# Software pipelining of the block loop: value weighing and output of block n-1 moved into block n, and the last value_a load split into pieces

A Trainium2 kernel in raw Bass, reviewed for correctness before it was run.

## The reference

~~~python
import numpy as np
import jax
import jax.numpy as jnp
def _softmax(x, axis=-1):
    return jax.nn.softmax(x, axis=axis)
def _gelu(x):
    return jax.nn.gelu(x, approximate=True)
def _silu(x):
    return jax.nn.silu(x)
def _sigmoid(x):
    return jax.nn.sigmoid(x)
def _layernorm(x, axis=-1, eps=1e-05):
    m = jnp.mean(x, axis=axis, keepdims=True)
    v = jnp.var(x, axis=axis, keepdims=True)
    return (x - m) / jnp.sqrt(v + eps)
def _scatter_add(tgt, idx, src, axis=0):
    return tgt.at[idx].add(src)
def _segment_sum(src, seg, n):
    return jax.ops.segment_sum(src, seg, n)
kernel_name = 'mk_rec_standalone_d1_rec_r8_fbc810'
def setup_inputs(seed: int=0):
    np.random.seed(seed)
    _w = jnp.asarray
    def _rec_inputs():
        import jax
        import jax.numpy as jnp
        _rk = jax.random.key(seed)
        r_target_key = -0.00154741 + 1.00114 * jax.random.normal(jax.random.fold_in(_rk, 1), (512, 64), jnp.float32)
        r_item_keys = -0.00010897 + 0.999902 * jax.random.normal(jax.random.fold_in(_rk, 2), (512, 200, 64), jnp.float32)
        r_item_values = 0.000157846 + 1.00013 * jax.random.normal(jax.random.fold_in(_rk, 3), (512, 200, 64), jnp.float32)
        r_mask = jax.random.randint(jax.random.fold_in(_rk, 4), (512, 200), 0, 2, jnp.int32)
        return (r_target_key, r_item_keys, r_item_values, r_mask)
    r_target_key, r_item_keys, r_item_values, r_mask = _rec_inputs()
    def _L0_rec_setup():
        import jax, jax.numpy as jnp
        import numpy as np
        B, L, D = (512, 200, 64)
        key = jax.random.key(seed)
        ks = jax.random.split(key, 7)
        target_key = jax.random.normal(ks[0], (B, D), dtype=jnp.float32)
        item_keys = jax.random.normal(ks[1], (B, L, D), dtype=jnp.float32)
        item_values = jax.random.normal(ks[2], (B, L, D), dtype=jnp.float32)
        mask = jax.random.randint(ks[3], (B, L), 0, 2, dtype=jnp.int32)
        scale = 1.0 / np.sqrt(D)
        W_target = jax.random.uniform(ks[4], (D, D), jnp.float32, -scale, scale)
        W_item = jax.random.uniform(ks[5], (D, D), jnp.float32, -scale, scale)
        W_value = jax.random.uniform(ks[6], (D, D), jnp.float32, -scale, scale)
        return {'target_key': target_key, 'item_keys': item_keys, 'item_values': item_values, 'mask': mask, 'W_target': W_target, 'W_item': W_item, 'W_value': W_value}
    _L0_rec_all = _L0_rec_setup()
    _L0_rec_in = {k: v for k, v in _L0_rec_all.items() if k in ('W_target', 'W_item', 'W_value')}
    del _L0_rec_all
    return {'r_target_key': r_target_key, 'r_item_keys': r_item_keys, 'r_item_values': r_item_values, 'r_mask': r_mask, 'L0_rec_W_target': _L0_rec_in['W_target'], 'L0_rec_W_item': _L0_rec_in['W_item'], 'L0_rec_W_value': _L0_rec_in['W_value']}
def reference(r_target_key, r_item_keys, r_item_values, r_mask, L0_rec_W_target, L0_rec_W_item, L0_rec_W_value):
    import jax
    import jax.numpy as jnp
    def _L0_rec_ref(target_key, item_keys, item_values, mask, W_target, W_item, W_value):
        import jax, jax.numpy as jnp
        import numpy as np
        B, L, D = (512, 200, 64)
        scaler = jnp.float32(D) ** 0.5
        q = target_key @ W_target.T
        k = jnp.einsum('bld,ed->ble', item_keys, W_item)
        v = jnp.einsum('bld,ed->ble', item_values, W_value)
        scores = jnp.einsum('bd,bld->bl', q, k) / scaler
        scores = scores + -100000000.0 * (1.0 - mask.astype(scores.dtype))
        w = jax.nn.softmax(scores, axis=1)
        return jnp.einsum('bl,bld->bd', w, v)
    y = _L0_rec_ref(r_target_key, r_item_keys, r_item_values, r_mask, L0_rec_W_target, L0_rec_W_item, L0_rec_W_value)
    return y
_drawn_inputs = setup_inputs
def setup_inputs(seed=0):
    import zlib
    import numpy as np
    out = dict(_drawn_inputs(seed))
    spreads = {}
    factors = {}
    for name, (base, spread) in spreads.items():
        noise = np.random.default_rng([zlib.crc32(name.encode()), seed]).standard_normal(out[name].shape)
        drawn = base * np.exp(spread * noise) if base else spread * noise
        out[name] = jnp.asarray(drawn.astype(out[name].dtype))
    for name, factor in factors.items():
        out[name] = (out[name] * factor).astype(out[name].dtype)
    return out
~~~

## The kernel before

This version passed the check below.

~~~python
from contextlib import ExitStack
import concourse.bass as bass
from concourse import mybir
ALU = mybir.AluOpType
ACT = mybir.ActivationFunctionType
F32 = mybir.dt.float32
AX_X = mybir.AxisListType.X
P = 128
GRP = 4
GU = P // GRP
NT = 2
QUADS = GU // 4
QUADS_T = QUADS // NT
OCT = 8
OCTS = GU // OCT
OCTS_T = OCTS // NT
PAIRS_T = GU // 2 // NT
FULL = 128
HALF = 64
EIGHTH = 8
REPS = P // EIGHTH
PITCH_Q = GU + 4
PITCH_O = GU + OCT
PITCH_OH = GU + 2 * OCT
PITCH_P = GU + 2
LATE = GU // NT
MASKED = 1.0e8
ROUND = 16
def masked_attention_kernel(nc, first, keys, values_a, values_b, out):
    B, D = out.shape
    L = FULL + HALF + EIGHTH
    NBLK = B // P
    VB = 2 * D
    OB = OCT * D
    QB = 2 * L
    KCOLS = QUADS_T * GRP * QB
    W_TARGET = KCOLS
    W_ITEM = W_TARGET + D
    TARGETS = W_ITEM + D
    W_VALUE = TARGETS + B // 2
    MASK = W_VALUE + D
    FIRST = MASK + NBLK * L
    assert tuple(first.shape) == (P, FIRST)
    assert 2 * D == P and B == 4 * P
    A_HALF = OB
    A_FULL = A_HALF + GRP * OB
    A_COLS = A_FULL + OCTS_T * GRP * OB
    B_FULL = GRP * OB
    B_COLS = B_FULL + OCTS_T * GRP * OB
    CUTS = (0, 5, 7, PAIRS_T)
    out_blocks = out.rearrange("(n u) d -> n u d", u=P)
    with ExitStack() as ctx:
        def sb(name, shape, dt=F32):
            return ctx.enter_context(nc.sbuf_tensor(name, shape, dt))
        def psum(name, shape):
            return ctx.enter_context(nc.psum_tensor(name, shape, F32))
        def sem(name):
            return ctx.enter_context(nc.semaphore(name))
        key_room = sb("key_room", [P, KCOLS + FIRST])
        first_tile = key_room[:, KCOLS:]
        key_slot = (key_room[:, KCOLS:2 * KCOLS], key_room[:, 0:KCOLS])
        w_target = first_tile[:, W_TARGET:W_ITEM]
        w_item = first_tile[:, W_ITEM:TARGETS]
        targets = first_tile[:, TARGETS:W_VALUE]
        w_value_twice = first_tile[:, W_VALUE:MASK]
        mask = first_tile[:, MASK:FIRST].bitcast(mybir.dt.int32)
        value_a = sb("value_a", [P, A_COLS])
        value_b = sb("value_b", [P, B_COLS])
        w_both = sb("w_both", [P, 2 * D])
        mask_bias = sb("mask_bias", [P, NBLK, L])
        ident = sb("ident", [P, P])
        own_parity = sb("own_parity", [P, P // 2, 2])
        own_octet = sb("own_octet", [P, GRP, NT, OCTS_T, OCT])
        place_in_quad = sb("place_in_quad", [P, 4])
        in_pair = sb("in_pair", [P, 2])
        in_octet = sb("in_octet", [P, OCT])
        sta_query = sb("sta_query", [P, GRP, QUADS, PITCH_Q])
        sta_full = sb("sta_full", [P, GRP, OCTS, PITCH_O])
        sta_half = sb("sta_half", [P, GRP, NT, PITCH_OH])
        sta_eighth = sb("sta_eighth", [P, P])
        late_full = sb("late_full", [P, GRP, LATE + PAIRS_T * PITCH_P])
        second_biased = sb("second_biased", [P, L])
        biased = sb("biased", [P, L])
        neg_max = sb("neg_max", [P, 1])
        expd = sb("expd", [P, L])
        half_twice = sb("half_twice", [P, 2, HALF])
        eighth_again = sb("eighth_again", [P, REPS, EIGHTH])
        exp_sum = sb("exp_sum", [P, NBLK])
        inv_sum = sb("inv_sum", [P, NBLK])
        context_slots = sb("context_slots", [P, OCT, D])
        context = sb("context", [P, D])
        context_late = sb("context_late", [P, 2, D])
        context_t = sb("context_t", [P, P])
        result = sb("result", [P, NBLK, D])
        ps_query = [psum(f"ps_query{h}", [P, B // 2]) for h in range(2)]
        ps_scores = psum("ps_scores", [P, 512])
        ps_turn_full = psum("ps_turn_full", [P, 512])
        ps_turn_rest = psum("ps_turn_rest", [P, 512])
        ps_context = psum("ps_context", [P, 512])
        ps_late = psum("ps_late", [P, 512])
        ps_small = psum("ps_small", [P, 512])
        ps_full_t = ps_turn_full[:, 0:P]
        ps_half_t = ps_turn_rest[:, 0:P]
        ps_eighth_t = ps_turn_rest[:, P:2 * P]
        ps_w_both = ps_small[:, 256:256 + 2 * D]
        ps_context_t = ps_small[:, 0:P]
        ps_project = ps_small[:, P:P + D]
        s_key = [sem(f"s_key{s}") for s in range(NT)]
        s_value = [sem(f"s_value{s}") for s in range(NT)]
        s_value_piece = [sem(f"s_value_piece{c}") for c in range(len(CUTS))]
        s_key_used = sem("s_key_used")
        s_value_used = sem("s_value_used")
        s_fill = sem("s_fill")
        s_ident = sem("s_ident")
        s_parity = sem("s_parity")
        s_own = sem("s_own")
        s_places = sem("s_places")
        s_query_zero = sem("s_query_zero")
        s_full_zero = sem("s_full_zero")
        s_half_zero = sem("s_half_zero")
        s_late_zero = sem("s_late_zero")
        s_both = sem("s_both")
        s_both_copied = sem("s_both_copied")
        s_query = sem("s_query")
        s_sta_query = sem("s_sta_query")
        s_mask_bias = sem("s_mask_bias")
        s_second = sem("s_second")
        s_biased = sem("s_biased")
        s_neg_max = sem("s_neg_max")
        s_exp = sem("s_exp")
        s_half_twice = sem("s_half_twice")
        s_eighth_again = sem("s_eighth_again")
        s_inv_sum = sem("s_inv_sum")
        s_turn_full = sem("s_turn_full")
        s_turn_rest = sem("s_turn_rest")
        s_sta_full = sem("s_sta_full")
        s_sta_rest = sem("s_sta_rest")
        s_late_done = sem("s_late_done")
        s_late_full = sem("s_late_full")
        s_slots = sem("s_slots")
        s_context = sem("s_context")
        s_context_late = sem("s_context_late")
        s_context_t = sem("s_context_t")
        s_context_t_copied = sem("s_context_t_copied")
        s_project = sem("s_project")
        s_result = sem("s_result")
        s_stored = sem("s_stored")
        block = ctx.enter_context(nc.Block())
        @block.sync
        def _(sp):
            for n in range(NBLK):
                for s in range(NT):
                    if n > 0:
                        sp.wait_ge(s_key_used, NT * (n - 1) + s + 1)
                    if n == 0 and s == 0:
                        sp.dma_start(first_tile, first).then_inc(s_key[s], 16)
                    else:
                        sp.dma_start(key_slot[s], keys[n * NT + s - 1]).then_inc(s_key[s], 16)
                if n > 0:
                    sp.wait_ge(s_value_used, NT * (n - 1) + 1)
                sp.dma_start(value_a[:], values_a[n]).then_inc(s_value[0], 16)
                if n > 0:
                    sp.wait_ge(s_value_used, NT * n)
                if n < NBLK - 1:
                    sp.dma_start(value_b[:], values_b[n]).then_inc(s_value[1], 16)
                else:
                    begin = 0
                    for c, cut in enumerate(CUTS):
                        end = B_FULL + cut * GRP * VB
                        sp.dma_start(value_b[:, begin:end], values_b[n][:, begin:end]).then_inc(s_value_piece[c], 16)
                        begin = end
        @block.gpsimd
        def _(pool):
            nc.gpsimd.memset(ident[:], 0.0).then_inc(s_fill, 1)
            pool.wait_ge(s_fill, 1)
            nc.gpsimd.affine_select(out=ident[:], in_=ident[:], compare_op=ALU.not_equal, fill=1.0, base=0,
                                    pattern=[[-1, P]], channel_multiplier=1).then_inc(s_ident, 1)
            nc.gpsimd.memset(sta_full[:], 0.0).then_inc(s_full_zero, 1)
            nc.gpsimd.memset(sta_half[:], 0.0).then_inc(s_half_zero, 1)
            nc.gpsimd.memset(own_octet[:], 1.0).then_inc(s_fill, 1)
            pool.wait_ge(s_fill, 2)
            def keep_rows(tile, columns, first_row, done):
                base, pattern = first_row
                nc.gpsimd.affine_select(out=columns, in_=columns, compare_op=ALU.is_ge, fill=0.0, base=-base,
                                        pattern=[[-step, count] for step, count in pattern],
                                        channel_multiplier=1).then_inc(s_fill, 1)
                pool.wait_ge(s_fill, done)
                nc.gpsimd.affine_select(out=columns, in_=columns, compare_op=ALU.is_ge, fill=0.0,
                                        base=base + EIGHTH - 1, pattern=[[step, count] for step, count in pattern],
                                        channel_multiplier=-1).then_inc(s_own, 1)
            octet_rows = [[OCTS_T * EIGHTH, GRP], [EIGHTH, OCTS_T], [0, OCT]]
            keep_rows(own_octet, own_octet[:, :, 0], (0, octet_rows), 3)
            keep_rows(own_octet, own_octet[:, :, 1], (HALF, octet_rows), 4)
            nc.gpsimd.memset(late_full[:], 0.0).then_inc(s_late_zero, 1)
            for n in range(NBLK):
                pool.wait_ge(s_exp, ROUND * (n + 1))
                if n > 0:
                    pool.wait_ge(s_turn_rest, n)
                nc.gpsimd.tensor_copy(half_twice[:], expd[:, FULL:FULL + HALF].unsqueeze(1).to_broadcast([P, 2, HALF])) \
                    .then_inc(s_half_twice, ROUND)
        @block.scalar
        def _(act):
            act.wait_ge(s_both, 2)
            nc.scalar.mul(w_both[:], ps_w_both, float(D) ** -0.5).then_inc(s_both_copied, 1)
            def place_odd_queries(n):
                if n == 0:
                    act.wait_ge(s_query_zero, 1)
                    act.wait_ge(s_query, 1)
                else:
                    act.wait_ge(s_query, 1)
                    act.wait_ge(s_key_used, NT * n)
                users = ps_query[n // 2][D:P, n % 2 * P:(n % 2 + 1) * P].rearrange("p (g i b e) -> p g i b e", g=GRP, b=2, e=2)
                nc.scalar.copy(sta_query[D:P, :, :, 1:4:2], users[:, :, :, :, 1]).then_inc(s_sta_query, ROUND // 2)
            def exponentials(n):
                act.wait_ge(s_neg_max, n + 1)
                if n > 0:
                    act.wait_ge(s_turn_full, n)
                    act.wait_ge(s_half_twice, ROUND * n)
                    act.wait_ge(s_eighth_again, ROUND * n)
                nc.scalar.activation(expd[:], biased[:], ACT.Exp, bias=neg_max[:, 0:1], scale=1.0,
                                     accum_out=exp_sum[:, n:n + 1]).then_inc(s_exp, ROUND)
            def place_full(n):
                if n == 0:
                    act.wait_ge(s_full_zero, 1)
                act.wait_ge(s_turn_full, n + 1)
                nc.scalar.copy(sta_full[:, :, :, 0:OCT], ps_full_t.rearrange("p (g o x) -> p g o x", g=GRP, x=OCT)) \
                    .then_inc(s_sta_full, ROUND)
            def place_late_full():
                act.wait_ge(s_late_zero, 1)
                nc.scalar.copy(
                    late_full[:, :, LATE:].rearrange("p g (i c) -> p g i c", c=PITCH_P)[:, :, :, 0:2],
                    ps_full_t.rearrange("p (g s i e) -> p g s i e", g=GRP, s=NT, e=2)[:, :, 1]).then_inc(s_late_full, 1)
            def copy_context_t(n):
                act.wait_ge(s_context_t, n + 1)
                if n > 0:
                    act.wait_ge(s_project, n)
                nc.scalar.copy(context_t[0:D, :], ps_context_t[0:D, :]).then_inc(s_context_t_copied, ROUND)
            def finish(n):
                act.wait_ge(s_project, n + 1)
                act.wait_ge(s_inv_sum, n + 1)
                nc.scalar.activation(result[:, n, :], ps_project, ACT.Copy, scale=inv_sum[:, n:n + 1]) \
                    .then_inc(s_result, 1)
                act.wait_ge(s_result, n + 1)
                act.dma_start(out_blocks[n], result[:, n, :]).then_inc(s_stored, 16)
            place_odd_queries(0)
            for n in range(NBLK - 1):
                exponentials(n)
                place_full(n)
                place_odd_queries(n + 1)
                copy_context_t(n)
                finish(n)
            exponentials(NBLK - 1)
            place_full(NBLK - 1)
            place_late_full()
            finish(NBLK - 1)
            act.wait_ge(s_stored, 16 * NBLK)
        @block.vector
        def _(dve):
            nc.vector.memset(sta_query[:], 0.0).then_inc(s_query_zero, 1)
            for e in range(2):
                nc.vector.memset(own_parity[e * D:(e + 1) * D, :, e], 1.0).then_inc(s_parity, 1)
                nc.vector.memset(own_parity[e * D:(e + 1) * D, :, 1 - e], 0.0).then_inc(s_parity, 1)
            dve.wait_ge(s_ident, 1)
            nc.vector.tensor_reduce(place_in_quad[:], ident[:].rearrange("p (q c) -> p c q", c=4), AX_X, ALU.add) \
                .then_inc(s_places, 1)
            nc.vector.tensor_reduce(in_octet[:], ident[:].rearrange("p (o x) -> p x o", x=OCT), AX_X, ALU.add) \
                .then_inc(s_places, 1)
            dve.wait_ge(s_places, 2)
            nc.vector.tensor_reduce(in_pair[:], place_in_quad[:].rearrange("p (b e) -> p b e", e=2), AX_X, ALU.add) \
                .then_inc(s_places, 1)
            def place_even_queries(n):
                if n == 0:
                    dve.wait_ge(s_query_zero, 1)
                    dve.wait_ge(s_query, 1)
                else:
                    dve.wait_ge(s_query, 1)
                    dve.wait_ge(s_key_used, NT * n)
                users = ps_query[n // 2][0:D, n % 2 * P:(n % 2 + 1) * P].rearrange("p (g i b e) -> p g i b e", g=GRP, b=2, e=2)
                nc.vector.tensor_copy(sta_query[0:D, :, :, 0:4:2], users[:, :, :, :, 0]).then_inc(s_sta_query, ROUND // 2)
            def shift(n):
                dve.wait_ge(s_key_used, NT * (n + 1))
                if n == 0:
                    dve.wait_ge(s_mask_bias, 1)
                    dve.wait_ge(s_places, 3)
                else:
                    dve.wait_ge(s_exp, ROUND * n)
                nc.vector.scalar_tensor_tensor(second_biased[:], ps_scores[:, L:2 * L], in_pair[:, 1:2],
                                               mask_bias[:, n, :], ALU.mult, ALU.add).then_inc(s_second, 1)
                dve.wait_ge(s_second, n + 1)
                nc.vector.scalar_tensor_tensor(biased[:], ps_scores[:, 0:L], in_pair[:, 0:1],
                                               second_biased[:], ALU.mult, ALU.add).then_inc(s_biased, 1)
                dve.wait_ge(s_biased, n + 1)
                nc.vector.tensor_reduce(neg_max[:], biased[:], AX_X, ALU.max, negate=True).then_inc(s_neg_max, 1)
            def repeat_eighth(n):
                dve.wait_ge(s_exp, ROUND * (n + 1))
                if n > 0:
                    dve.wait_ge(s_turn_rest, n)
                nc.vector.tensor_copy(eighth_again[:],
                                      expd[:, FULL + HALF:L].unsqueeze(1).to_broadcast([P, REPS, EIGHTH])) \
                    .then_inc(s_eighth_again, ROUND)
            def place_rest(n):
                if n == 0:
                    dve.wait_ge(s_half_zero, 1)
                    dve.wait_ge(s_own, 2)
                dve.wait_ge(s_turn_rest, n + 1)
                halves = ps_half_t.rearrange("p (g s o x) -> p g s o x", g=GRP, s=NT, x=OCT)
                nc.vector.tensor_copy(sta_half[0:HALF, :, :, 0:OCT], halves[0:HALF, :, :, 0]) \
                    .then_inc(s_sta_rest, ROUND // 4)
                nc.vector.tensor_copy(sta_half[HALF:P, :, :, OCT:2 * OCT], halves[HALF:P, :, :, 1]) \
                    .then_inc(s_sta_rest, ROUND // 4)
                nc.vector.tensor_tensor(sta_eighth[:], ps_eighth_t, own_octet[:].rearrange("p g s o x -> p (g s o x)"),
                                        ALU.mult).then_inc(s_sta_rest, ROUND // 2)
            def invert_sum(n):
                dve.wait_ge(s_exp, ROUND * (n + 1))
                nc.vector.reciprocal(inv_sum[:, n:n + 1], exp_sum[:, n:n + 1]).then_inc(s_inv_sum, 1)
            def take_context(n):
                dve.wait_ge(s_value_used, NT * (n + 1))
                if n > 0:
                    dve.wait_ge(s_context, ROUND * n)
                    dve.wait_ge(s_context_t, n)
                nc.vector.tensor_tensor(context_slots[:], ps_context[:].rearrange("p (x d) -> p x d", x=OCT),
                                        in_octet[:].unsqueeze(2).to_broadcast([P, OCT, D]), ALU.mult) \
                    .then_inc(s_slots, 1)
                dve.wait_ge(s_slots, n + 1)
                nc.vector.tensor_reduce(context[:], context_slots[:].rearrange("p x d -> p d x"), AX_X, ALU.add) \
                    .then_inc(s_context, ROUND)
            def add_late():
                dve.wait_ge(s_context, ROUND * NBLK)
                dve.wait_ge(s_late_done, 1)
                nc.vector.tensor_tensor(context_late[:], ps_late[:, 0:VB].rearrange("p (e d) -> p e d", e=2),
                                        context[:].unsqueeze(1).to_broadcast([P, 2, D]), ALU.add) \
                    .then_inc(s_context_late, 1)
            def keep_own_late():
                dve.wait_ge(s_parity, 4)
                dve.wait_ge(s_project, NBLK - 1)
                dve.wait_ge(s_context_t, NBLK)
                nc.vector.tensor_tensor(context_t[:], ps_context_t, own_parity[:].rearrange("p i e -> p (i e)"),
                                        ALU.mult).then_inc(s_context_t_copied, ROUND)
            place_even_queries(0)
            dve.wait_ge(s_key[0], 16)
            nc.vector.tensor_scalar(mask_bias[:].rearrange("p n l -> p (n l)"), mask, -1.0, MASKED, ALU.add, ALU.mult).then_inc(s_mask_bias, 1)
            for n in range(NBLK):
                shift(n)
                repeat_eighth(n)
                place_rest(n)
                invert_sum(n)
                if n < NBLK - 1:
                    place_even_queries(n + 1)
                take_context(n)
            add_late()
            keep_own_late()
        @block.tensor
        def _(pe):
            pe.wait_ge(s_key[0], 16)
            for h in range(2):
                rows = slice(h * D, (h + 1) * D)
                nc.tensor.matmul(ps_w_both[rows, :], w_target[rows, :],
                                 w_item[rows, :].unsqueeze(1).to_broadcast([D, 2, D]),
                                 start=True, stop=True).then_inc(s_both, 1)
            pe.wait_ge(s_both_copied, 1)
            for h in range(2):
                rows = slice(h * D, (h + 1) * D)
                last = nc.tensor.matmul(ps_query[h][:], w_both[rows, :], targets[rows, :], start=True, stop=True)
            last.then_inc(s_query, 1)
            def window(sta, g, i):
                return sta[:, g].rearrange("p i c -> p (i c)")[:, i * GU:(i + 1) * GU]
            def score(done):
                for s in range(NT):
                    pe.wait_ge(s_key[s], done)
                    if s == 0:
                        pe.wait_ge(s_sta_query, done)
                    for k in range(QUADS_T):
                        for g in range(GRP):
                            c = (k * GRP + g) * QB
                            last = nc.tensor.matmul(
                                ps_scores[g * GU:(g + 1) * GU, 0:QB], window(sta_query, g, s * QUADS_T + k),
                                key_slot[s][:, c:c + QB], start=s == 0 and k == 0,
                                stop=s == NT - 1 and k == QUADS_T - 1)
                    last.then_inc(s_key_used, 1)
            def turn_weights(done):
                pe.wait_ge(s_exp, done)
                nc.tensor.transpose(ps_full_t, expd[:, 0:FULL], ident[:]).then_inc(s_turn_full, 1)
                pe.wait_ge(s_half_twice, done)
                nc.tensor.transpose(ps_half_t, half_twice[:].rearrange("p r l -> p (r l)"), ident[:])
                pe.wait_ge(s_eighth_again, done)
                nc.tensor.transpose(ps_eighth_t, eighth_again[:].rearrange("p r l -> p (r l)"), ident[:]) \
                    .then_inc(s_turn_rest, 1)
            def weigh_a(done):
                pe.wait_ge(s_value[0], done)
                pe.wait_ge(s_sta_full, done)
                for k in range(OCTS_T):
                    for g in range(GRP):
                        c = A_FULL + (k * GRP + g) * OB
                        nc.tensor.matmul(ps_context[g * GU:(g + 1) * GU, :], window(sta_full, g, k),
                                         value_a[:, c:c + OB], start=k == 0, stop=False)
                pe.wait_ge(s_sta_rest, done)
                nc.tensor.matmul(ps_context[:], sta_eighth[:], value_a[:, 0:OB], start=False, stop=False)
                for g in range(GRP):
                    c = A_HALF + g * OB
                    last = nc.tensor.matmul(ps_context[g * GU:(g + 1) * GU, :], window(sta_half, g, 0),
                                            value_a[:, c:c + OB], start=False, stop=False)
                last.then_inc(s_value_used, 1)
            def weigh_b(done):
                pe.wait_ge(s_value[1], done)
                for g in range(GRP):
                    c = g * OB
                    nc.tensor.matmul(ps_context[g * GU:(g + 1) * GU, :], window(sta_half, g, 1),
                                     value_b[:, c:c + OB], start=False, stop=False)
                for k in range(OCTS_T):
                    for g in range(GRP):
                        c = B_FULL + (k * GRP + g) * OB
                        last = nc.tensor.matmul(ps_context[g * GU:(g + 1) * GU, :], window(sta_full, g, OCTS_T + k),
                                                value_b[:, c:c + OB], start=False, stop=k == OCTS_T - 1)
                last.then_inc(s_value_used, 1)
            def turn_context(done):
                pe.wait_ge(s_ident, 1)
                pe.wait_ge(s_context, done)
                nc.tensor.transpose(ps_context_t[0:D, :], context[:], ident[:]).then_inc(s_context_t, 1)
            def project(done, rows):
                pe.wait_ge(s_context_t_copied, done)
                nc.tensor.matmul(ps_project, context_t[0:rows, :], w_value_twice[0:rows, :], start=True, stop=True) \
                    .then_inc(s_project, 1)
            def weigh_late():
                pe.wait_ge(s_value_piece[0], 16)
                for g in range(GRP):
                    c = g * OB
                    last = nc.tensor.matmul(ps_context[g * GU:(g + 1) * GU, :], window(sta_half, g, 1),
                                            value_b[:, c:c + OB], start=False, stop=True)
                last.then_inc(s_value_used, 1)
                pe.wait_ge(s_late_full, 1)
                for k in range(PAIRS_T):
                    if k in CUTS:
                        pe.wait_ge(s_value_piece[CUTS.index(k) + 1], 16)
                    for g in range(GRP):
                        c = B_FULL + (k * GRP + g) * VB
                        last = nc.tensor.matmul(ps_late[g * GU:(g + 1) * GU, 0:VB], late_full[:, g, k * GU:(k + 1) * GU],
                                                value_b[:, c:c + VB], start=k == 0, stop=k == PAIRS_T - 1)
                last.then_inc(s_late_done, 1)
            def turn_context_late():
                pe.wait_ge(s_context_late, 1)
                nc.tensor.transpose(ps_context_t, context_late[:].rearrange("p e d -> p (e d)"), ident[:]) \
                    .then_inc(s_context_t, 1)
            with nc.Fori(ROUND, ROUND * (NBLK + 1), ROUND, engines=[mybir.EngineType.PE]) as done:
                score(done)
                turn_weights(done)
                weigh_a(done)
                with pe.If(done < ROUND * NBLK):
                    weigh_b(done)
                    turn_context(done)
                    project(done, D)
            weigh_late()
            turn_context_late()
            project(ROUND * NBLK, P)
def kernel(**inputs):
    import numpy as np
    import concourse.bacc as bacc
    from concourse.bass_utils import run_bass_kernel_spmd
    target, mask = np.asarray(inputs["r_target_key"]), np.asarray(inputs["r_mask"])
    B, L = mask.shape
    D = target.shape[1]
    NBLK = B // P
    tiles = NBLK * NT
    k = np.asarray(inputs["r_item_keys"]).reshape(NBLK, GRP, NT, QUADS_T, 2, 2, L, D)
    k = k.transpose(0, 2, 5, 7, 3, 1, 4, 6).reshape(tiles, P, QUADS_T * GRP * 2 * L)
    v = np.asarray(inputs["r_item_values"]).reshape(NBLK, GRP, NT, OCTS_T, OCT, L, D)
    full = v[..., 0:FULL, :].transpose(0, 2, 5, 3, 1, 4, 6).reshape(NBLK, NT, FULL, OCTS_T * GRP * OCT * D)
    half = v[..., FULL:FULL + HALF, :].transpose(0, 2, 3, 5, 1, 4, 6).reshape(NBLK, NT, P, GRP * OCT * D)
    eighth = v[..., FULL + HALF:L, :].transpose(0, 2, 1, 3, 5, 4, 6).reshape(NBLK, NT, HALF, OCT * D)
    late = v[NBLK - 1, :, 1].reshape(GRP, PAIRS_T, 2, L, D)
    late_full = late[..., 0:FULL, :].transpose(3, 1, 0, 2, 4).reshape(FULL, PAIRS_T * GRP * 2 * D)
    eighth = eighth.reshape(NBLK, P, OCT * D)
    full_b = full[:, 1].copy()
    full_b[NBLK - 1] = late_full
    values_b = np.concatenate([half[:, 1], full_b], axis=2)
    halves = np.split(np.asarray(target).T, 2, axis=1)
    small = np.concatenate([
        np.concatenate([inputs["L0_rec_W_target"], inputs["L0_rec_W_item"], half_targets,
                        np.asarray(inputs["L0_rec_W_value"]).T], axis=1) for half_targets in halves], axis=0)
    mask_rows = np.ascontiguousarray(mask.reshape(NBLK, P, L).transpose(1, 0, 2).reshape(P, NBLK * L))
    small = np.concatenate([small, mask_rows.view(np.float32)], axis=1)
    arrays = {
        "first": np.concatenate([k[0], small], axis=1),
        "keys": k[1:],
        "values_a": np.concatenate([eighth, half[:, 0], full[:, 0]], axis=2),
        "values_b": values_b,
    }
    arrays = {name: np.ascontiguousarray(a) for name, a in arrays.items()}
    nc = bacc.Bacc("TRN2", target_bir_lowering=False, num_devices=1)
    args = [nc.dram_tensor(name, a.shape, mybir.dt.from_np(a.dtype), kind="ExternalInput").ap()
            for name, a in arrays.items()]
    out = nc.dram_tensor("out", target.shape, F32, kind="ExternalOutput").ap()
    masked_attention_kernel(nc, *args, out)
    r = run_bass_kernel_spmd(nc, [arrays], core_ids=[0])
    return r.results[0]["out"]
~~~

## The change

The change staggers the work so that TensorE scores block n before it finishes weighing block n-1, which keeps it busy while the softmax of block n runs on the other engines. The second half of the weighing, the context transpose and the projection of block n-1 move into trip n. ScalarE, VectorE and the load queue are reordered to match. For the last block the `value_a` load is cut into two octet pieces, each with its own semaphore, and a rest, so that weighing can start as soon as the first piece lands.

~~~diff
--- before.py
+++ after.py
@@ -105,8 +105,9 @@
         ps_w_both = ps_small[:, 256:256 + 2 * D]
         ps_context_t = ps_small[:, 0:P]
         ps_project = ps_small[:, P:P + D]
         s_key = [sem(f"s_key{s}") for s in range(NT)]
+        s_octet_piece = [sem(f"s_octet_piece{k}") for k in range(OCTS_T)]
         s_value = [sem(f"s_value{s}") for s in range(NT)]
         s_value_piece = [sem(f"s_value_piece{c}") for c in range(len(CUTS))]
         s_key_used = sem("s_key_used")
         s_value_used = sem("s_value_used")
@@ -147,19 +148,28 @@
         s_stored = sem("s_stored")
         block = ctx.enter_context(nc.Block())
         @block.sync
         def _(sp):
-            for n in range(NBLK):
+            def load_keys(n):
                 for s in range(NT):
                     if n > 0:
                         sp.wait_ge(s_key_used, NT * (n - 1) + s + 1)
                     if n == 0 and s == 0:
                         sp.dma_start(first_tile, first).then_inc(s_key[s], 16)
                     else:
                         sp.dma_start(key_slot[s], keys[n * NT + s - 1]).then_inc(s_key[s], 16)
+            def load_values_a(n):
                 if n > 0:
                     sp.wait_ge(s_value_used, NT * (n - 1) + 1)
-                sp.dma_start(value_a[:], values_a[n]).then_inc(s_value[0], 16)
+                if n < NBLK - 1:
+                    sp.dma_start(value_a[:], values_a[n]).then_inc(s_value[0], 16)
+                else:
+                    for k in range(OCTS_T):
+                        begin = A_FULL + k * GRP * OB
+                        end = begin + GRP * OB
+                        sp.dma_start(value_a[:, begin:end], values_a[n][:, begin:end]).then_inc(s_octet_piece[k], 16)
+                    sp.dma_start(value_a[:, 0:A_FULL], values_a[n][:, 0:A_FULL]).then_inc(s_value[0], 16)
+            def load_values_b(n):
                 if n > 0:
                     sp.wait_ge(s_value_used, NT * n)
                 if n < NBLK - 1:
                     sp.dma_start(value_b[:], values_b[n]).then_inc(s_value[1], 16)
@@ -168,8 +178,14 @@
                     for c, cut in enumerate(CUTS):
                         end = B_FULL + cut * GRP * VB
                         sp.dma_start(value_b[:, begin:end], values_b[n][:, begin:end]).then_inc(s_value_piece[c], 16)
                         begin = end
+            for n in range(NBLK):
+                load_keys(n)
+                if n > 0:
+                    load_values_b(n - 1)
+                load_values_a(n)
+            load_values_b(NBLK - 1)
         @block.gpsimd
         def _(pool):
             nc.gpsimd.memset(ident[:], 0.0).then_inc(s_fill, 1)
             pool.wait_ge(s_fill, 1)
@@ -242,17 +258,18 @@
                     .then_inc(s_result, 1)
                 act.wait_ge(s_result, n + 1)
                 act.dma_start(out_blocks[n], result[:, n, :]).then_inc(s_stored, 16)
             place_odd_queries(0)
-            for n in range(NBLK - 1):
+            for n in range(NBLK):
                 exponentials(n)
+                if n < NBLK - 1:
+                    place_odd_queries(n + 1)
                 place_full(n)
-                place_odd_queries(n + 1)
-                copy_context_t(n)
-                finish(n)
-            exponentials(NBLK - 1)
-            place_full(NBLK - 1)
-            place_late_full()
+                if n == NBLK - 1:
+                    place_late_full()
+                if n > 0:
+                    copy_context_t(n - 1)
+                    finish(n - 1)
             finish(NBLK - 1)
             act.wait_ge(s_stored, 16 * NBLK)
         @block.vector
         def _(dve):
@@ -341,13 +358,15 @@
             nc.vector.tensor_scalar(mask_bias[:].rearrange("p n l -> p (n l)"), mask, -1.0, MASKED, ALU.add, ALU.mult).then_inc(s_mask_bias, 1)
             for n in range(NBLK):
                 shift(n)
                 repeat_eighth(n)
-                place_rest(n)
                 invert_sum(n)
                 if n < NBLK - 1:
                     place_even_queries(n + 1)
-                take_context(n)
+                if n > 0:
+                    take_context(n - 1)
+                place_rest(n)
+            take_context(NBLK - 1)
             add_late()
             keep_own_late()
         @block.tensor
         def _(pe):
@@ -384,23 +403,34 @@
                 nc.tensor.transpose(ps_half_t, half_twice[:].rearrange("p r l -> p (r l)"), ident[:])
                 pe.wait_ge(s_eighth_again, done)
                 nc.tensor.transpose(ps_eighth_t, eighth_again[:].rearrange("p r l -> p (r l)"), ident[:]) \
                     .then_inc(s_turn_rest, 1)
-            def weigh_a(done):
-                pe.wait_ge(s_value[0], done)
-                pe.wait_ge(s_sta_full, done)
-                for k in range(OCTS_T):
-                    for g in range(GRP):
-                        c = A_FULL + (k * GRP + g) * OB
-                        nc.tensor.matmul(ps_context[g * GU:(g + 1) * GU, :], window(sta_full, g, k),
-                                         value_a[:, c:c + OB], start=k == 0, stop=False)
+            def weigh_octets(k):
+                for g in range(GRP):
+                    c = A_FULL + (k * GRP + g) * OB
+                    nc.tensor.matmul(ps_context[g * GU:(g + 1) * GU, :], window(sta_full, g, k),
+                                     value_a[:, c:c + OB], start=k == 0, stop=False)
+            def weigh_a_rest(done):
                 pe.wait_ge(s_sta_rest, done)
                 nc.tensor.matmul(ps_context[:], sta_eighth[:], value_a[:, 0:OB], start=False, stop=False)
                 for g in range(GRP):
                     c = A_HALF + g * OB
                     last = nc.tensor.matmul(ps_context[g * GU:(g + 1) * GU, :], window(sta_half, g, 0),
                                             value_a[:, c:c + OB], start=False, stop=False)
                 last.then_inc(s_value_used, 1)
+            def weigh_a(done):
+                pe.wait_ge(s_value[0], done)
+                pe.wait_ge(s_sta_full, done)
+                for k in range(OCTS_T):
+                    weigh_octets(k)
+                weigh_a_rest(done)
+            def weigh_a_pieces():
+                pe.wait_ge(s_sta_full, ROUND * NBLK)
+                for k in range(OCTS_T):
+                    pe.wait_ge(s_octet_piece[k], 16)
+                    weigh_octets(k)
+                pe.wait_ge(s_value[0], 16 * NBLK)
+                weigh_a_rest(ROUND * NBLK)
             def weigh_b(done):
                 pe.wait_ge(s_value[1], done)
                 for g in range(GRP):
                     c = g * OB
@@ -440,15 +470,19 @@
                 pe.wait_ge(s_context_late, 1)
                 nc.tensor.transpose(ps_context_t, context_late[:].rearrange("p e d -> p (e d)"), ident[:]) \
                     .then_inc(s_context_t, 1)
             with nc.Fori(ROUND, ROUND * (NBLK + 1), ROUND, engines=[mybir.EngineType.PE]) as done:
+                before = done - ROUND
                 score(done)
+                with pe.If(done > ROUND):
+                    weigh_b(before)
                 turn_weights(done)
-                weigh_a(done)
+                with pe.If(done > ROUND):
+                    turn_context(before)
+                    project(before, D)
                 with pe.If(done < ROUND * NBLK):
-                    weigh_b(done)
-                    turn_context(done)
-                    project(done, D)
+                    weigh_a(done)
+            weigh_a_pieces()
             weigh_late()
             turn_context_late()
             project(ROUND * NBLK, P)
 def kernel(**inputs):
~~~

## The check

The check is the build for the chip, then a run in the instruction-level simulator with its race detector on. The run must end, and the outputs must be finite and agree with the reference within bounds. The ways it can end:

A. it passes
B. a data race: two accesses to the same memory (SBUF, PSUM or DRAM) that nothing orders, a PSUM bank conflict among them
C. a semaphore race: a wait that different increments can meet, or an increment or clear that is not ordered with a wait and can change what the wait sees
D. deadlock or hang: instructions wait on each other for ever, whether the build finds the cycle, the simulator stops, or the run times out
E. NaN or inf turns up in an output or on the way
F. wrong values: finite, but they differ from the reference by more than the check allows
G. a read of memory that was never written or still holds another tile's data, or an access out of bounds
H. the build refuses the kernel: no space, an operand or instruction that the hardware rules do not allow, or a check of the builder such as low-precision accumulation
I. the chip stops the program with an error

## The review, before the run

Trips are n = 0..3, `done` = 16(n+1), `before` = 16n. TensorE now runs score(n), weigh_b(n-1), turn_weights(n), turn_context(n-1), project(n-1), weigh_a(n). After the loop come weigh_a_pieces, weigh_late, turn_context_late and project(64, P).

**Counts.** `s_value_used` still rises in the order a0, b0, a1, b1, a2, b2, a3, late = 1..8. The load waits (1, 3, 5 for `value_a`; 2, 4, 6 for `value_b`) and the `take_context` waits (2, 4, 6, 8) match it. `s_value[0]` receives 16 from each of three whole loads and 16 from the rest piece, so `pe.wait_ge(s_value[0], 16 * NBLK)` is met. Each earlier load on that semaphore was already waited for, so two are never in flight together.

**Pieces.** Piece k covers `A_FULL + k*GRP*OB` for `GRP*OB` columns, exactly what `weigh_octets(k)` reads. The rest piece `0:A_FULL` covers the eighth and half columns. All are issued after `s_value_used` >= 5, so weigh_a(2) has finished reading.

**Deadlock.** `load_values_b(n-1)` follows `load_keys(n)`, which needs only score(n-1). `take_context(n-1)` needs weigh_b(n-1), which precedes turn_weights(n). `copy_context_t(n-1)` needs turn_context(n-1), and TensorE reaches that without `place_rest(n)`. No cycle found.

**ps_context.** weigh_a(n) restarts the bank after turn_context(n-1) has waited for `s_context`, so the VectorE read is finished. Only score(n+1) runs between weigh_a(n) and weigh_b(n), and it writes another bank, so the accumulation survives.

**sta_full, sta_half, sta_eighth.** Their rewrites wait for `s_turn_full` / `s_turn_rest` n+1, signalled after weigh_b(n-1). Safe.

**ps_scores, sta_query.** score(n+1) needs `place_even_queries(n+1)`, which follows `shift(n)`. The query copies wait for score(n). Safe.

**ps_turn_full, ps_turn_rest.** turn_weights(n+1) follows weigh_a(n), which waited for `s_sta_full` and `s_sta_rest`. Safe.

**expd, context, context_t.** Their waits are unchanged and still cover every reader.

**ps_small: least trusted.** `ps_context_t` (columns 0:128) and `ps_project` (128:192) share this bank. ScalarE reads `ps_project` in `finish(n)`. Nothing but ScalarE waits for `s_result`, so TensorE learns that `finish` is over only from a later ScalarE signal.

- Before, `finish(n-1)` preceded `exponentials(n)` and `place_full(n)`, so weigh_a(n)'s wait on `s_sta_full` covered it.
- Now, for inner trips, project(n) runs in trip n+1 after turn_weights(n+1). That waits for `s_exp` of block n+1, issued after `finish(n-1)`. finish(0) against project(1) and finish(1) against project(2) are therefore ordered.
- For the last pair, ScalarE issues `exponentials(3)`, `place_full(3)`, `place_late_full()`, `copy_context_t(2)`, `finish(2)`, `finish(3)`. After project(2), TensorE waits for `s_sta_full`, `s_octet_piece`, `s_value[0]`, `s_sta_rest`, `s_value_piece`, `s_late_full`, `s_context_late` and `s_context_t_copied`.
- The ScalarE signals among these, `s_sta_full` 64 and `s_late_full`, both come before `finish(2)`. The last increment of `s_context_t_copied` is VectorE's in `keep_own_late`, which waits for `s_parity`, `s_project` >= 3 and `s_context_t` >= 4, never `s_result`.

So ScalarE's read of `ps_project` in `finish(2)` and TensorE's write of the same bytes in `project(ROUND * NBLK, P)` have no ordering path. The write by `turn_context_late` and the read in `keep_own_late` touch the same bank unordered too. The Trainium skill's page on PSUM says such accesses must be guarded by bank and quadrant. In time, `finish(2)` probably ends well before, because weigh_a_pieces and weigh_late lie between. Values would then be right, but a detector that follows semaphores would still object.

**Build.** `done - ROUND` and `done > ROUND` are new register expressions beside the existing `done < ROUND * NBLK`; small risk. Two semaphores are added, and SBUF is unchanged.

Chances: A 13%, B 77%, C 2%, D 2%, E 1%, F 1%, G 1%, H 2%, I 1%.

Forecast: B.

## The result

The version failed with a data race.

~~~text
PsumBankConflict: PSUM bank conflict (core 0): PE WRITE(ps_small) and the earlier Activation READ(ps_small) both use PSUM bank 7, partitions 0-31, and nothing orders them: the earlier instruction is Activation instruction #22 and engine PE is only synchronized with Activation instructions through #21. Two engines may not access one 2048-byte PSUM bank within the same 32-partition quadrant at the same time, reads included and whether or not their bytes overlap (here partitions 0-127 on Activation and 0-127 on PE): the bank is one single-ported RAM per partition and the hardware does not arbitrate. On trn2 the NEFF runs to completion and NRT reports TRAINIUM_NC_ERROR_TYPE_PSUM_COLLISION (NRT_EXEC_COMPLETED_WITH_ERR, code 1004), a colliding read can return corrupted data and a colliding Activation or DVE write is mostly dropped; measured for every pairing of a PE write, an Activation read or write and a DVE read or write in one block, clean across quadrants and across banks. Order the two with a semaphore wait, or put them on different banks. (neuron-cc's scheduler fences such pairs, in a pass concourse does not run; Tile serializes the accesses to each PSUM bank.)
Prior Instruction I-178 : ACT Activation wait:S[s_inv_sum]>=3 out=[dt.float32@result_set+128:[[256, 128], [1, 64]]] in=[dt.float32@ps_small_set+128:[[512, 128], [1, 64]], 0, dt.float32@inv_sum_set+2:[[4, 128], [1, 1]], 0] func=ActivationFunctionType.Copy  update:S[s_result]++1
Current Instruction I-474 :  PE Matmult wait:S[s_context_late]>=1 out=[dt.float32@ps_small_set:[[512, 128], [1, 128]]] in=[dt.float32@ident_set:[[128, 128], [1, 128]], dt.float32@context_late_set:[[128, 128], [1, 128]]] start_tensor_calc=True stop_tensor_calc=True is_transpose=True tile_size=(128, 128) tile_position=(0, 0)  update:S[s_context_t]++1
~~~

## The repair

A later version passed the same check. Against the failing version:

~~~diff
--- before.py
+++ after.py
@@ -468,10 +468,13 @@
                 last.then_inc(s_late_done, 1)
             def turn_context_late():
                 pe.wait_ge(s_context_late, 1)
+                pe.wait_ge(s_result, NBLK - 1)
                 nc.tensor.transpose(ps_context_t, context_late[:].rearrange("p e d -> p (e d)"), ident[:]) \
                     .then_inc(s_context_t, 1)
+            before_register = pe.alloc_register("before")
+            pe.reg_mov(before_register, 0)
             with nc.Fori(ROUND, ROUND * (NBLK + 1), ROUND, engines=[mybir.EngineType.PE]) as done:
-                before = done - ROUND
+                before = pe.snap(before_register)
                 score(done)
                 with pe.If(done > ROUND):
                     weigh_b(before)
@@ -481,6 +484,7 @@
                     project(before, D)
                 with pe.If(done < ROUND * NBLK):
                     weigh_a(done)
+                pe.reg_add(before_register, before_register, ROUND)
             weigh_a_pieces()
             weigh_late()
             turn_context_late()
~~~

## Which parts matter

Each of these was run through the same check:

- only the part of the repair at lines 471 to 474 (from `nc.tensor.transpose(ps_context_t, context_late[:].rearrange("p e d -> `) of the failing version: read memory that it had not written, or went out of bounds ("RuntimeError: Attempt to read data for sbuf tensor value_b (id: 8) accessed memory that's uninitialized")

## Why

**The two accesses.** The message names an Activation read of `ps_small` at offset 128 that waits for `s_inv_sum` >= 3 and scales by `inv_sum` at offset 2. Only `finish(2)` fits: `act.wait_ge(s_inv_sum, n + 1)` and `inv_sum[:, n:n + 1]` with n = 2. The PE write waits for `s_context_late` >= 1 and fills columns 0:128 of `ps_small`. That is the transpose in `turn_context_late`. The bytes are disjoint (128:192 against 0:128), but `ps_context_t` and `ps_project` share one bank, so the report is a bank conflict.

**What lost the order.** No PE wait in the failing version names `s_result`. TensorE learns that a `finish` is over only from a later ScalarE signal.
- Before the change, `finish(n)` ended each ScalarE trip, so `exponentials(3)` came after `finish(2)`. TensorE's `pe.wait_ge(s_exp, done)` in the last trip therefore covered `finish(2)`.
- The change puts `finish(n - 1)` at the end of trip n. In the last trip ScalarE runs `exponentials(3)`, `place_full(3)`, `place_late_full()`, `copy_context_t(2)`, `finish(2)`, and then `finish(3)`.
- TensorE's last waits on ScalarE are met by steps before `finish(2)`: `s_exp` and `s_sta_full` at 64, `s_late_full`, and `s_context_t_copied` at 48 in `project(before, D)`. The 48 comes from `copy_context_t(2)`, the step just before `finish(2)`. This agrees with the message that PE is synchronized through Activation #21 while the read is #22.
- `s_context_late` comes from VectorE, whose last wait on ScalarE is for `s_exp`. It adds nothing later.

Inner trips are ordered. `turn_context(n)` runs in trip n+1 after TensorE has waited for `exponentials(n + 1)`, which follows `finish(n - 1)`. Only the last block has no later exponentials to carry the news.

**The repair.** The line that answers the message is `pe.wait_ge(s_result, NBLK - 1)` before the transpose. `s_result` rises by 1 per `finish`, on the reading activation itself. `finish(3)` needs `s_project` >= 4, which comes only after this transpose. So the value 3 means that `finish(0)` to `finish(2)` are complete. This is a real order and does not merely quiet the check. By the code it also covers the later `project(ROUND * NBLK, P)`, which overwrites the bytes `finish(2)` reads, and the VectorE read in `keep_own_late`, which waits for `s_context_t` >= 4. It cannot deadlock: `finish(2)` needs `s_project` >= 3, and `project(2)` stands earlier on TensorE.

**The register lines.** `before_register` starts at 0 and gains ROUND per trip, giving 0, 16, 32, 48, the same values as `done - ROUND`. They have no part in the reported conflict. The failing run used `done - ROUND` in the trips with `done > ROUND` and reached the code after the loop with nothing earlier reported.

**The run of a part.** Lines 471 to 474 take in the new wait, the register set-up and the `snap`, but not `pe.reg_add`. `before` then stays 0, so in the trip with `done` = 32 `weigh_b(0)` waits for `s_value[1]` >= 0, which always holds. TensorE reads `value_b` before its first load lands, hence the uninitialised read. That run stops before `turn_context_late`, so it shows only that the register lines need the increment.

**Not settled.** The `s_result` wait alone, with `before = done - ROUND` kept, is the smallest repair the code supports; it is not run. Why the register replaced the expression is not shown. The failing run stopped before its outputs were compared, so it does not show whether the expression had any other fault.

## On a chip

It is a real hazard: the Trainium skill's page on PSUM says that a TensorE write and a ScalarE read in one bank and quadrant at the same time end the run with status 1004 and mostly give the reader wrong data, which here would be rows of block 2's output. Whether the two would overlap in time is not shown; by the code `weigh_a_pieces` and `weigh_late` lie between `project(2)` and the transpose, so `finish(2)` may usually be over first.

## The review in hindsight

The forecast and the cause were right. The deciding step was asking which ScalarE signal tells TensorE that `finish` is over ("Nothing but ScalarE waits for `s_result`") and then following that separately for the inner trips and for the last pair, where both remaining ScalarE signals "come before `finish(2)`".

One small flaw: the headline pair was `finish(2)` against `project(ROUND * NBLK, P)`, which touch the same bytes. The bank rule ignores bytes, so the first conflict is the earlier transpose in `turn_context_late`. The review named that write only as a second case.

Its list of waits also starts after `project(2)` and so leaves out the wait inside `project(2)` for `copy_context_t(2)`. That is the closest ScalarE step before `finish(2)` that TensorE knows of. It does not alter the conclusion.

## What to carry to other kernels

When a loop is pipelined by moving a consumer to a later trip, list every order that held only because a later signal of the same engine came after that consumer, and check each again. Check the last trip apart from the inner ones, because no following trip carries the signal there. In PSUM, do this per bank and quadrant: a TensorE transpose into columns 0:128 of a bank conflicts with an unordered ScalarE read of columns 128:192 of the same bank on the same partitions. A register kept by hand needs its increment, since a wait for 0 always passes.
